# Expert-loop activations transposed by DMA as 16-bit halves, with a separate buffer for the second norm's rows

A Trainium2 kernel in raw Bass, reviewed for correctness before it was run.

## The reference

~~~python
import numpy as np
import jax
import jax.numpy as jnp
def _softmax(x, axis=-1):
    return jax.nn.softmax(x, axis=axis)
def _gelu(x):
    return jax.nn.gelu(x, approximate=True)
def _silu(x):
    return jax.nn.silu(x)
def _sigmoid(x):
    return jax.nn.sigmoid(x)
def _layernorm(x, axis=-1, eps=1e-05):
    m = jnp.mean(x, axis=axis, keepdims=True)
    v = jnp.var(x, axis=axis, keepdims=True)
    return (x - m) / jnp.sqrt(v + eps)
def _scatter_add(tgt, idx, src, axis=0):
    return tgt.at[idx].add(src)
def _segment_sum(src, seg, n):
    return jax.ops.segment_sum(src, seg, n)
kernel_name = 'mk_adaln_d1_jaxref_r8_2445a7'
def setup_inputs(seed: int=0):
    np.random.seed(seed)
    _w = jnp.asarray
    def _L0_attn_setup():
        import jax, jax.numpy as jnp
        import numpy as np
        EPS = 1e-15
        HEAD_DIM = 32
        PAD_VAL = 1.0
        key = jax.random.key(seed)
        k1, k2, k3, k4 = jax.random.split(key, 4)
        B, N, C = (2, 512, 256)
        s = 1.0 / np.sqrt(C).astype(np.float32)
        x = jax.random.normal(k1, (B, N, C), jnp.float32)
        w_qkv = jax.random.normal(k2, (3 * C, C), jnp.float32) * s
        w_proj = jax.random.normal(k3, (C, C), jnp.float32) * s
        b_proj = jax.random.normal(k4, (C,), jnp.float32) * 0.01
        return {'x': x, 'w_qkv': w_qkv, 'w_proj': w_proj, 'b_proj': b_proj}
    _L0_attn_in = _L0_attn_setup()
    def _L0_ffn_setup():
        import jax, jax.numpy as jnp
        import numpy as np
        H = 256
        M = 176
        E = 32
        TOPK = 6
        G = 8
        TOPK_G = 4
        SH = 2
        B, S = (1, 128)
        key = jax.random.key(seed)
        ks = jax.random.split(key, 9)
        sc = 0.02
        return {'x': jax.random.normal(ks[0], (B, S, H), dtype=jnp.float32), 'w_router': jax.random.normal(ks[1], (H, E), dtype=jnp.float32) * sc, 'corr_bias': jax.random.normal(ks[2], (E,), dtype=jnp.float32) * 0.1, 'gate_w': jax.random.normal(ks[3], (E, H, M), dtype=jnp.float32) * sc, 'up_w': jax.random.normal(ks[4], (E, H, M), dtype=jnp.float32) * sc, 'down_w': jax.random.normal(ks[5], (E, M, H), dtype=jnp.float32) * sc, 'sh_gate_w': jax.random.normal(ks[6], (H, M * SH), dtype=jnp.float32) * sc, 'sh_up_w': jax.random.normal(ks[7], (H, M * SH), dtype=jnp.float32) * sc, 'sh_down_w': jax.random.normal(ks[8], (M * SH, H), dtype=jnp.float32) * sc}
    _L0_ffn_in = _L0_ffn_setup()
    _L0_c = _w((lambda *s: np.random.randn(*s).astype(np.float32) * 0.05)(2, 256))
    _L0_wmod = _w((lambda *s: np.random.randn(*s).astype(np.float32) * 0.05)(256, 6 * 256) * 256 ** (-0.5))
    _d = {'L0_attn_x': _L0_attn_in['x'], 'L0_attn_w_qkv': _L0_attn_in['w_qkv'], 'L0_attn_w_proj': _L0_attn_in['w_proj'], 'L0_attn_b_proj': _L0_attn_in['b_proj'], 'L0_ffn_w_router': _L0_ffn_in['w_router'], 'L0_ffn_corr_bias': _L0_ffn_in['corr_bias'], 'L0_ffn_gate_w': _L0_ffn_in['gate_w'], 'L0_ffn_up_w': _L0_ffn_in['up_w'], 'L0_ffn_down_w': _L0_ffn_in['down_w'], 'L0_ffn_sh_gate_w': _L0_ffn_in['sh_gate_w'], 'L0_ffn_sh_up_w': _L0_ffn_in['sh_up_w'], 'L0_ffn_sh_down_w': _L0_ffn_in['sh_down_w'], 'L0_c': _L0_c, 'L0_wmod': _L0_wmod}
    _x0 = _d['L0_attn_x']
    _d['L0_attn_x'] = jax.random.normal(jax.random.fold_in(jax.random.key(seed), 1), (2, 1024, 256), dtype=_x0.dtype)
    del _x0
    return _d
def reference(L0_attn_x, L0_attn_w_qkv, L0_attn_w_proj, L0_attn_b_proj, L0_ffn_w_router, L0_ffn_corr_bias, L0_ffn_gate_w, L0_ffn_up_w, L0_ffn_down_w, L0_ffn_sh_gate_w, L0_ffn_sh_up_w, L0_ffn_sh_down_w, L0_c, L0_wmod):
    def _L0_attn_ref(x, w_qkv, w_proj, b_proj):
        import jax, jax.numpy as jnp
        import numpy as np
        EPS = 1e-15
        HEAD_DIM = 32
        PAD_VAL = 1.0
        B, N, C = x.shape
        d = HEAD_DIM
        h = C // d
        qkv = (x @ w_qkv.T).reshape(B, N, 3, C)
        q, k, v = (qkv[:, :, 0], qkv[:, :, 1], qkv[:, :, 2])
        def to_heads(t):
            return t.reshape(B, N, h, d).transpose(0, 2, 3, 1)
        q = jax.nn.relu(to_heads(q))
        k = jax.nn.relu(to_heads(k))
        v = to_heads(v)
        v_pad = jnp.pad(v, ((0, 0), (0, 0), (0, 1), (0, 0)), constant_values=PAD_VAL)
        vk = jnp.einsum('bhen,bhdn->bhed', v_pad, k)
        out = jnp.einsum('bhed,bhdn->bhen', vk, q)
        out = out[:, :, :-1] / (out[:, :, -1:] + EPS)
        out = out.reshape(B, C, N).transpose(0, 2, 1)
        return out @ w_proj.T + b_proj
    def _L0_ffn_ref(x, w_router, corr_bias, gate_w, up_w, down_w, sh_gate_w, sh_up_w, sh_down_w):
        import jax, jax.numpy as jnp
        import numpy as np
        H = 256
        M = 176
        E = 32
        TOPK = 6
        G = 8
        TOPK_G = 4
        SH = 2
        B, S = (1, 128)
        b, s, h = x.shape
        xf = x.reshape(-1, h)
        T = xf.shape[0]
        logits = xf @ w_router
        scores = jax.nn.sigmoid(logits)
        sfc = scores + corr_bias
        grp = sfc.reshape(T, G, E // G)
        top2, _ = jax.lax.top_k(grp, 2)
        group_scores = top2.sum(-1)
        _, gidx = jax.lax.top_k(group_scores, TOPK_G)
        group_mask = jax.nn.one_hot(gidx, G, dtype=jnp.float32).sum(axis=1) > 0
        score_mask = jnp.repeat(group_mask, E // G, axis=1)
        masked = jnp.where(score_mask, sfc, -jnp.inf)
        _, topk_idx = jax.lax.top_k(masked, TOPK)
        topk_w = jnp.take_along_axis(scores, topk_idx, axis=1)
        combine = jnp.zeros((T, E), dtype=x.dtype).at[jnp.arange(T)[:, None], topk_idx].add(topk_w)
        g = jnp.einsum('th,ehm->etm', xf, gate_w)
        u = jnp.einsum('th,ehm->etm', xf, up_w)
        eo = jnp.einsum('etm,emh->eth', jax.nn.silu(g) * u, down_w)
        routed = jnp.einsum('te,eth->th', combine, eo)
        shared = jax.nn.silu(xf @ sh_gate_w) * (xf @ sh_up_w) @ sh_down_w
        return (routed + shared).reshape(b, s, h)
    x = L0_attn_x
    mod = (_silu(L0_c) @ L0_wmod).reshape(L0_c.shape[0], 6, 1, -1)
    sa, ca, ga, sb, cb, gb = (mod[:, 0], mod[:, 1], mod[:, 2], mod[:, 3], mod[:, 4], mod[:, 5])
    ga = (2 * (ga >= 0) - 1) * jnp.maximum(jnp.abs(ga), 0.25)
    gb = (2 * (gb >= 0) - 1) * jnp.maximum(jnp.abs(gb), 0.25)
    h = _layernorm(x, axis=-1) * (1 + ca) + sa
    x = x + ga * _L0_attn_ref(h, L0_attn_w_qkv, L0_attn_w_proj, L0_attn_b_proj)
    h = _layernorm(x, axis=-1) * (1 + cb) + sb
    x = x + gb * _L0_ffn_ref(h, L0_ffn_w_router, L0_ffn_corr_bias, L0_ffn_gate_w, L0_ffn_up_w, L0_ffn_down_w, L0_ffn_sh_gate_w, L0_ffn_sh_up_w, L0_ffn_sh_down_w)
    return x
_drawn_inputs = setup_inputs
def setup_inputs(seed=0):
    import zlib
    import numpy as np
    out = dict(_drawn_inputs(seed))
    spreads = {}
    factors = {'L0_attn_w_qkv': 4.927,
     'L0_attn_w_proj': 4.499,
     'L0_attn_b_proj': 8.0,
     'L0_ffn_w_router': 8.0,
     'L0_ffn_corr_bias': 8.0,
     'L0_ffn_gate_w': 8.0,
     'L0_ffn_up_w': 8.0,
     'L0_ffn_down_w': 8.0,
     'L0_ffn_sh_gate_w': 8.0,
     'L0_ffn_sh_up_w': 8.0,
     'L0_ffn_sh_down_w': 8.0,
     'L0_c': 3.778,
     'L0_wmod': 3.798}
    for name, (base, spread) in spreads.items():
        noise = np.random.default_rng([zlib.crc32(name.encode()), seed]).standard_normal(out[name].shape)
        drawn = base * np.exp(spread * noise) if base else spread * noise
        out[name] = jnp.asarray(drawn.astype(out[name].dtype))
    for name, factor in factors.items():
        out[name] = (out[name] * factor).astype(out[name].dtype)
    return out
~~~

## The kernel before

This version passed the check below.

Parts that the change does not touch are left out, as marked.

~~~python
def build_block(nc, x_in, w_qkv, w_proj, b_proj, w_router, corr_bias, gate_w, up_w, down_w,
                sh_gate_w, sh_up_w, sh_down_w, cond, w_mod, out):
    import concourse.bass as bass
    from concourse import mybir
    from contextlib import ExitStack
    f32, i32, u32, bf16 = mybir.dt.float32, mybir.dt.int32, mybir.dt.uint32, mybir.dt.bfloat16
    ALU, ACT, AX = mybir.AluOpType, mybir.ActivationFunctionType, mybir.AxisListType
    P = 128
    B, N, C = x_in.shape
    T = B * N
    NT = T // P
    TB = NT // B
    GT = 4
    NG = TB // GT
    W = GT * P
    KC = C // P
    HD = 32
    NH = C // HD
    HH = NH // KC
    VE = HD + 1
    E, _, M = gate_w.shape
    M2 = 2 * M
    KD = M // 2
    SM = sh_gate_w.shape[1]
    SC = [(a, min(P, SM - a)) for a in range(0, SM, P)]
    TOPK, G, TOPG = 6, 8, 4
    EG = E // G
    NBLK = (T * TOPK - E) // P + E + 1
    TURNS = -(-NBLK // 4)
    FEWEST = T * TOPK // P // 4 - 1
    MAP_W = P + 8
    XW = C + 2 * E
    REC = E + 1
    PAIR_ROWS = T * E
    LN_EPS, DIV_EPS, GUARD = 1e-5, 1e-15, 0.25
    LOW = -1.5e38
# ... lines 37 to 39 left out
    with ctx:
        def sb(name, shape, dt=f32):
            return ctx.enter_context(nc.sbuf_tensor(name, shape, dt))
        def sem(name):
            return ctx.enter_context(nc.semaphore(name))
# ... lines 45 to 52 left out
        pair_rows = nc.dram_tensor("pair_rows", (PAIR_ROWS, XW), f32).ap()
        gb_dram = nc.dram_tensor("gate_rows", (1, B * C), f32).ap()
        x1_dram = nc.dram_tensor("x1_rows", (T, C), f32).ap()
        token_sums = [nc.dram_tensor(f"token_sums{a}", (T, C), f32).ap() for a in range(2)]
        x1_tiles = x1_dram.rearrange("(b p i) c -> p b i c", b=B, p=P)
        sums_v = [a.rearrange("(b p i) c -> p b i c", b=B, p=P) for a in token_sums]
        EARLY = 24
# ... lines 60 to 63 left out
        XH = sb("XH", [P, NT, XW])
        X = XH[:, :, 0:C]
# ... lines 66 to 114 left out
        rank = part(GT * E).rearrange("p (i e) -> p i e", i=GT)
        later = part(E * GT).rearrange("p (e i) -> p e i", e=E)
        tri = part(P // 2).bitcast(bf16)
        ones_bf = part(P // 2).bitcast(bf16)
        weighed = part(GT * TOPK * E).rearrange("p (i k e) -> p i k e", i=GT, k=TOPK)
        more = part(E * NT).rearrange("p (e n) -> p e n", e=E)
        seg = part(4 * E).rearrange("p (a e) -> p a e", a=4)
        iota_n = part(NT)
        bias_bc = part(E)
        stats = part(NT * 6).rearrange("p (i k) -> p i k", i=NT)
        mv = part(NT * 2).rearrange("p (i k) -> p i k", i=NT)
        mv2 = part(NT * 2).rearrange("p (i k) -> p i k", i=NT)
        before = part(GT * E).rearrange("p (e i) -> p e i", i=GT)
        pair = part(4 * GT * G).rearrange("p (a m h) -> p a m h", a=2, h=2)
        gs = part(TB * G).rearrange("p (i g) -> p i g", i=TB)
        gmask = part(TB * G).rearrange("p (i g) -> p i g", i=TB)
        top = part(TB * 8).rearrange("p (i k) -> p i k", i=TB)
        top_f = part(TB * 8).rearrange("p (i k) -> p i k", i=TB)
        top_i = part(TB * 8).bitcast(u32).rearrange("p (i k) -> p i k", i=TB)
        part = shared_part(tok_buf, NT * C // 2)
        R = 4
        xg = part(R * C).rearrange("p (s c) -> p s c", s=R)
        xT = part(2 * C).rearrange("p (s k n) -> p s k n", s=2, k=KC)
        aT = part(2 * 2 * P).rearrange("p (s m n) -> p s m n", s=2, m=2)
        part = shared_part(tok_buf[:, NT * C // 2:], NT * C // 2)
        yw = part(R * C).rearrange("p (s c) -> p s c", s=R)
        act_g = part(2 * M).rearrange("p (s m) -> p s m", s=2)
        act = part(2 * M).rearrange("p (s m) -> p s m", s=2)
        rec = part(R * REC).rearrange("p (s w) -> p s w", s=R)
        pair_weight = part(R)
        map_i = down[96:97, 0:2 * MAP_W + 1].bitcast(i32)
        assert KD <= 96
        gb_again = gate_up[:, 2 * NT * C:2 * NT * C + B * C].rearrange("p (b c) -> p b c", b=B)
        sums = gate_up[:, 0:2 * NT * C].rearrange("p (a i c) -> p a i c", a=2, i=NT)
        banks = [ctx.enter_context(nc.psum_tensor(f"bank{i}", [P, 512], f32)) for i in range(8)]
        filled = [sem(f"bank{i}_filled") for i in range(8)]
        drained = [sem(f"bank{i}_drained") for i in range(8)]
        ld_c, ld_mod, ld_qkv, ld_proj, ld_route, ld_sh = (sem("ld_" + n) for n in ("c", "mod", "qkv", "proj", "route", "shared"))
        ld_mod_rows = sem("ld_mod_rows")
        ld_x = [sem(f"ld_x{i}") for i in range(NT // GT)]
        ld_early, ld_late = sem("ld_early_weights"), sem("ld_late_weights")
        consts, ident_ready = sem("constants_ready"), sem("identity_ready")
        pool_passed = sem("pool_passed_waits")
        dve_own, pool_own = sem("dve_own_steps"), sem("pool_own_steps")
        var_ready, rstd_ready, xn_ready, xb_ready = (sem(n) for n in ("var_ready", "rstd_ready", "xn_ready", "xb_ready"))
        cs_ready, wpT_ready, kv_used = (
            sem(n) for n in ("csB_ready", "gated_projection_ready", "keys_values_used"))
        var2_ready, rstd2_ready, h2_ready = (sem(n) for n in ("var2_ready", "rstd2_ready", "h2_ready"))
        x1_stored = [sem(f"x1_stored{g}") for g in range(NT // GT)]
        x1_back = sem("x1_back")
        sel_ready, recs_ready, dispatched = (sem(n) for n in ("chosen_ready", "rows_ready", "rows_dispatched"))
        zeros_ready, sums_clear, heads_clear = sem("zeros_ready"), sem("token_sums_clear"), sem("segment_heads_clear")
        dest_ready = sem("destinations_ready")
        sh_stored = [sem(f"shared_rows_stored{s}") for s in range(2)]
        mapf_ready = sem("map_columns_ready")
        gb_ready, gb_stored, gb_back = sem("gate_rows_ready"), sem("gate_rows_stored"), sem("gate_rows_back")
        rec_loaded = [sem(f"block_records_loaded{s}") for s in range(R)]
        x_loaded = [sem(f"block_rows_loaded{s}") for s in range(R)]
        weight_ready = sem("pair_weight_ready")
        scattered = [sem(f"scattered{s}") for s in range(R)]
        x_turned, xT_copied, gu_done, silu_done, act_done, act_turned, aT_copied, y_done, y_scaled = (
            sem(n) for n in ("x_turned", "xT_copied", "gate_up_done", "silu_done", "act_done", "act_turned", "aT_copied", "y_done", "y_scaled"))
        OT = 2
        POOL_ADDS = (1, 3, 5, 6)
        fetched = [sem(f"sums_fetched{g}") for g in range(NT // OT)]
        pool_added, out_ready, stored = sem("gpsimd_sums_added"), sem("out_ready"), sem("out_stored")
        use = {}
        uses = [0] * 8
        def plan(key, bank):
            uses[bank] += 1
            use[key] = bank, uses[bank]
# ... lines 186 to 270 left out
        plan_rows(1, 1, (4, 5))
        def of(key):
            return banks[use[key][0]]
        def fill(pe, key):
# ... lines 275 to 284 left out
        def free(key):
            return drained[use[key][0]]
        def await_computed(eng, key):
            eng.wait_ge(full(key), use[key][1])
        def await_read(eng, key):
            eng.wait_ge(free(key), use[key][1])
        def wait(eng, s, value):
            if not isinstance(value, int) or value > 0:
                eng.wait_ge(s, value)
# ... lines 294 to 318 left out
        def _(sp):
# ... lines 320 to 328 left out
            for g in range(2, NT // GT):
                sp.dma_start(X[:, g * GT:(g + 1) * GT, :], x_v[:, g // NG, g % NG * GT:(g % NG + 1) * GT, :]).then_inc(ld_x[g], 16)
            sp.dma_start(router[:, :, :], w_router.rearrange("(k p) e -> p k e", p=P)).then_inc(ld_route, 16)
            sp.dma_start(bias_bc[:, :], corr_bias.partition_broadcast(P)).then_inc(ld_route, 16)
# ... lines 333 to 350 left out
            for b in range(B):
                for g in range(NG):
                    for i in range(GT - 2, GT):
                        await_read(sp, ("proj", b, g * GT + i))
                    t = b * TB + g * GT
                    sp.dma_start(x1_tiles[:, b, g * GT:(g + 1) * GT, :], X[:, t:t + GT, :]).then_inc(x1_stored[t // GT], 16)
            sp.wait_ge(h2_ready, NT)
            sp.wait_ge(gb_stored, 16)
            for m in range(2):
                sp.dma_start(dn_v[0:KD, m, :].rearrange("p (e c) -> p e c", e=E),
                             down_w[:, m * KD:(m + 1) * KD, :].rearrange("e p c -> p e c")).then_inc(ld_late, 16)
            SP = mybir.EngineType.SP
            sp.wait_ge(recs_ready, 2 * B)
            sp.wait_ge(mapf_ready, 1)
            load_gate_up(EARLY, E, ld_late)
            await_read(sp, ("map",))
            sp.wait_ge(dispatched, 16 * NT * TOPK)
            def load_rows(c, col):
                sp.dma_start(xg[:, c, :], pair_rows[bass.DynSlice(col, P, E), 0:C]).then_inc(x_loaded[c], 16)
            def load_records(c, col):
                sp.dma_start(rec[:, c, :], pair_rows[bass.DynSlice(col, P, E), C:C + REC]).then_inc(rec_loaded[c], 16)
            cols = load_values(sp, SP, 1, 0, 0)
            for c in range(R):
                load_rows(c, cols[c])
            def step(turn, last):
                cols = load_values(sp, SP, 1, turn, 0)
                for c in range(R):
                    n = R * turn + c
                    if not last:
                        sp.wait_ge(x_turned, n + 1)
                        load_rows(c, cols[c + R])
                    if first(n):
                        load_records(c, cols[c])
                    if not last or c + 1 < R:
                        if not isinstance(n, int) or n + 1 >= R:
                            sp.wait_ge(dest_ready, n + 2 - R)
                        load_records((c + 1) % R, cols[c + 1])
                if isinstance(turn, int) and turn == 0:
                    for g in range(NT // GT):
                        t = g * GT
                        sp.dma_start(X[:, t:t + GT, :], x1_tiles[:, t // TB, t % TB:t % TB + GT, :]).then_inc(x1_back, 16)
            last_turn = blocks(sp, step)
# ... lines 393 to 412 left out
        def _(pool):
            done = [0]
            def link(ins):
                done[0] += 1
                ins.then_inc(pool_own, 1)
                pool.wait_ge(pool_own, done[0])
            nc.gpsimd.memset(sh_rows[:, :, :], 0.0).then_inc(zeros_ready, 1)
            link(nc.gpsimd.memset(ident[:, :], 0.0))
# ... lines 421 to 426 left out
            def first_deviation(g):
                a, z = g * GT, (g + 1) * GT
                pool.wait_ge(var_ready, z)
                power(rstd[:, a:z], mv[:, a:z, 1], GT).then_inc(rstd_ready, 1)
            first_deviation(0)
# ... lines 432 to 450 left out
            for g in range(1, NT // GT):
                first_deviation(g)
            pool.wait_ge(wpT_ready, 1)
            for t in range(NT):
                pool.wait_ge(xn_ready, t + 1)
                nc.gpsimd.tensor_tensor(X[:, t, :], X[:, t, :], bga[:, t // TB, :], ALU.add).then_inc(xb_ready, 1)
            def second_deviation(b, g):
                a = b * TB + g * GT
                pool.wait_ge(var2_ready, a + GT)
                power(rstd2[:, a:a + GT], mv2[:, a:a + GT, 1], GT).then_inc(rstd2_ready, 1)
            def dispatch(a, z):
                for n in range(a, z):
                    t, k = n // TOPK, n % TOPK
                    pool.wait_ge(recs_ready, t // GT + 1)
                    nc.gpsimd.indirect_dma_start(
                        out=pair_rows, out_offset=bass.IndirectOffsetOnAxis(ap=rows_i[:, t, k:k + 1], axis=0),
                        in_=XH[:, t, :], in_offset=None).then_inc(dispatched, 16)
            second_deviation(0, 0)
            second_deviation(0, 1)
            pool.wait_ge(heads_clear, 16)
            dispatch(0, 25)
            second_deviation(1, 0)
            dispatch(25, 32)
            second_deviation(1, 1)
            dispatch(32, NT * TOPK)
            pool.wait_ge(sums_clear, 16)
            for s in range(2):
                pool.wait_ge(sh_stored[s], 16 * (NT // 2))
            def scatter(c, n, turns):
                pool.wait_ge(y_scaled, n + 1)
                pool.wait_ge(dest_ready, n + 1)
                wait(pool, scattered[(c - 2) % R], 16 * turns)
                pool.sem_inc(pool_passed, 1)
                nc.gpsimd.indirect_dma_start(
# ... lines 485 to 495 left out
            for g in POOL_ADDS:
                pool.wait_ge(fetched[g], 32)
                total = sums[:, 0, g * OT:(g + 1) * OT, :]
                nc.gpsimd.tensor_tensor(total, total, sums[:, 1, g * OT:(g + 1) * OT, :], ALU.add).then_inc(pool_added, 1)
        @program.scalar
        def _(act_e):
# ... lines 502 to 504 left out
            for g in range(2 * KC):
                key = ("wT", g)
                ps = await_result(act_e, key)
                n = 3 * C // 2
                nc.scalar.activation(wT[:, g // 2, (g % 2) * n:(g % 2 + 1) * n], ps[:, 0:n], ACT.Copy).then_inc(free(key), 1)
            def tokens(b, g):
                for k in range(KC):
                    key = ("hT", b, g, k)
                    ps = await_result(act_e, key)
                    if b == 0 and g == 0 and k == 0:
                        await_read(act_e, ("modT",))
                    nc.scalar.activation(hT[:, k, :], ps[:, :], ACT.Identity, bias=modT[:, k, b:b + 1],
                                         scale=modT[:, KC + k, b:b + 1]).then_inc(free(key), 1)
            def queries(b, g, k):
                key = ("q", b, g, k)
                ps = await_result(act_e, key)
                if b >= 1:
                    await_computed(act_e, ("o", b - 1, (g + 1) * GT - 1))
                nc.scalar.activation(qT[:, k, g * W:(g + 1) * W], ps[:, :], ACT.Relu).then_inc(free(key), 1)
            def head(b, g):
# ... lines 525 to 527 left out
            def tile(b, i):
# ... lines 529 to 531 left out
                if t >= 2:
                    if (t - 2) % TB == TB - 1:
                        await_computed(act_e, ("vk", (t - 2) // TB, KC - 1))
                    else:
                        act_e.wait_ge(kv_used, t - 1 - (t - 2) // TB)
# ... lines 537 to 539 left out
                nc.scalar.activation(vv[:, t % 2, :, 0:HD], ps[:, C:2 * C].rearrange("p (h e) -> p h e", h=NH),
                                     ACT.Copy).then_inc(free(key), 1)
            def tiles(b, g):
                for i in range(g * GT, (g + 1) * GT):
                    tile(b, i)
            def attend(b):
                for i in range(TB):
                    key = ("oT", b, i)
                    ps = await_result(act_e, key)
                    if i >= 2:
                        await_computed(act_e, ("proj", b, i - 2))
                    nc.scalar.activation(oT[:, i % 2], ps[:, 0:C].rearrange("p (k n) -> p k n", k=KC),
                                         ACT.Copy).then_inc(free(key), 1)
                    if b == 0:
                        beside(i + 1)
# ... lines 555 to 563 left out
            def turned(b, g):
                for k in range(KC):
                    key = ("h2T", b, g, k)
                    ps = await_result(act_e, key)
                    nc.scalar.activation(h2T[:, b, k, g * W:(g + 1) * W], ps[:, :], ACT.Copy).then_inc(free(key), 1)
            def scores(b, g):
                key = ("router", b, g)
                ps = await_result(act_e, key)
                t = b * TB + g * GT
                nc.scalar.activation(score_cols[:, t:t + GT, :], ps[:, 0:GT * E].rearrange("p (i e) -> p i e", i=GT),
                                     ACT.Sigmoid).then_inc(free(key), 1)
            def hidden(b, g):
                for m, (a, n) in enumerate(SC):
                    key = ("sg", b, g, m)
                    ps = await_result(act_e, key)
                    if (b, g) != (0, 0) and m == 0:
                        await_computed(act_e, ("sd", b, g * GT - 1) if g else ("sd", b - 1, TB - 1))
                    nc.scalar.activation(sT[0:n, m, :], ps[0:n, :], ACT.Silu).then_inc(free(key), 1)
            def shared_rows(b, g):
                for i in range(g * GT, (g + 1) * GT):
                    t = b * TB + i
                    key = ("sd", b, i)
                    ps = await_result(act_e, key)
                    if t == 0:
                        act_e.wait_ge(sums_clear, 16)
                        act_e.wait_ge(heads_clear, 16)
                    wait(act_e, sh_stored[t % 2], 16 * (t // 2))
                    nc.scalar.activation(sh_rows[:, t % 2, :], ps[:, 0:C], ACT.Copy).then_inc(free(key), 1)
                    await_read(act_e, key)
                    act_e.dma_start(sums_v[0][:, b, i, :], sh_rows[:, t % 2, :]).then_inc(sh_stored[t % 2], 16)
            head(0, 0)
            tiles(0, 0)
            head(0, 1)
            tiles(0, 1)
            attend(0)
            load_sigmoid()
            turned(0, 0)
            scores(0, 0)
            for i in range(GT - 1):
                tile(1, i)
            turned(0, 1)
            scores(0, 1)
            tile(1, GT - 1)
            head(1, 1)
            tiles(1, 1)
            attend(1)
            load_sigmoid()
            turned(1, 0)
            scores(1, 0)
            hidden(0, 0)
            load_sigmoid()
            turned(1, 1)
            scores(1, 1)
            shared_rows(0, 0)
            hidden(0, 1)
            shared_rows(0, 1)
            for g in range(NG):
                hidden(1, g)
                shared_rows(1, g)
            def silu(c, n):
                act_e.wait_ge(gu_done, n + 1)
                if not isinstance(n, int) or n >= 2:
                    act_e.wait_ge(act_done, n - 1)
                nc.scalar.activation(act_g[:, c % 2, :], banks[1 + c % 2][:, 0:M], ACT.Silu).then_inc(silu_done, 1)
            def copy_act(c, n):
                act_e.wait_ge(act_turned, n + 1)
                wait(act_e, y_done, n - 1)
                nc.scalar.activation(aT[0:KD, c % 2, :, :], banks[3][0:KD, 0:2 * P].rearrange("p (m n) -> p m n", m=2),
                                     ACT.Copy).then_inc(aT_copied, 1)
            def weigh(c, n):
                act_e.wait_ge(y_done, n + 1)
                act_e.wait_ge(weight_ready, n + 1)
                if not isinstance(n, int) or n >= R:
                    act_e.wait_ge(pool_passed, n - 1)
                nc.scalar.activation(yw[:, c, :], banks[4 + c % 2][:, 0:C], ACT.Copy,
                                     scale=pair_weight[:, c:c + 1]).then_inc(y_scaled, 1)
            await_read(act_e, ("map",))
            silu(0, 0)
            def step(turn, last):
# ... lines 643 to 653 left out
        def _(dve):
# ... lines 655 to 665 left out
            def link_free(ins, key):
                ins.then_inc(free(key), 1)
                await_read(dve, key)
            V = nc.vector
            def first_norm(g):
# ... lines 671 to 681 left out
            normalise(0)
            await_read(dve, ("c",))
            V.tensor_copy(csB, csT.unsqueeze(3).broadcast_to([P, KC, B, P])).then_inc(cs_ready, 1)
            ps = await_result(dve, ("modT",))
# ... lines 686 to 729 left out
            def tile_step(b, i):
# ... lines 731 to 744 left out
                if rows_here:
                    await_read(dve, rows_key)
                    statistics = mark(V.bn_stats(stats[:, t, :], X[:, t, :]))
                if heads_here:
                    after(inverse)
                    if i >= 2:
                        await_computed(dve, ("oT", b, i - 2))
                    V.tensor_tensor(o[:, i % 2, :].rearrange("p (h e) -> p h e", h=NH), heads[:, :, 0:HD],
                                    rden[:, i % 2, :].unsqueeze(2).broadcast_to([P, NH, HD]), ALU.mult).then_inc(free(heads_key), 1)
                if rows_here:
                    after(statistics)
                    V.bn_aggr(mv2[:, t, :], stats[:, t, :]).then_inc(var2_ready, 1)
            def second_norm(b, g):
                dve.wait_ge(rstd2_ready, b * NG + g + 1)
                dve.wait_ge(var2_ready, b * TB + (g + 1) * GT)
                dve.wait_ge(x1_stored[b * NG + g], 16)
                for i in range(g * GT, (g + 1) * GT):
                    t = b * TB + i
                    last = V.scalar_tensor_tensor(out=X[:, t, :], in0=X[:, t, :], scalar=mv2[:, t, 0:1],
                                                  in1=rows[:, b, 2, :], op0=ALU.subtract, op1=ALU.mult)
                link(last)
                for i in range(g * GT, (g + 1) * GT):
                    t = b * TB + i
                    V.scalar_tensor_tensor(out=X[:, t, :], in0=X[:, t, :], scalar=rstd2[:, t:t + 1],
                                           in1=rows[:, b, 1, :], op0=ALU.mult, op1=ALU.add).then_inc(h2_ready, 1)
            def over(ap, shape, axis):
                return ap.unsqueeze(axis).broadcast_to(shape)
            def choose(b, g):
                half = slice(g * GT, (g + 1) * GT)
                t = b * TB + g * GT
                shape = [P, GT, E]
                await_read(dve, ("router", b, g))
                if b == 0 and g == 0:
                    dve.wait_ge(ld_route, 32)
# ... lines 779 to 803 left out
                else:
                    await_computed(dve, ("ranks", 0, g))
                one, compared = largest(gs, TOPG, G)
                link(compared)
# ... lines 808 to 814 left out
                compared.then_inc(sel_ready, 1)
                dve.wait_ge(sel_ready, b * NG + g + 1)
            def place(b, g):
                key = ("ranks", b, g)
# ... lines 819 to 839 left out
            def hidden(b, g):
                for m, (a, n) in enumerate(SC):
                    key = ("su", b, g, m)
                    ps = await_result(dve, key)
                    await_read(dve, ("sg", b, g, m))
                    V.tensor_tensor(sT[0:n, m, :], sT[0:n, m, :], ps[0:n, :], ALU.mult).then_inc(free(key), 1)
            attend(0)
# ... lines 847 to 886 left out
            hidden(1, 0)
            await_computed(dve, ("map",))
            link(V.memset(map_i, 0))
            link(V.tensor_copy(map_i[0:1, 2 * MAP_W:2 * MAP_W + 1], mapf[0:1, 2:3]))
            ps = await_result(dve, ("map",))
            link(V.tensor_scalar(own_expert, ps[:, 2 * P:3 * P], iota_p[:, 0:1], None, ALU.is_gt))
            link(V.scalar_tensor_tensor(out=own_expert, in0=ps[:, 3 * P:4 * P], scalar=iota_p[:, 0:1], in1=own_expert,
                                        op0=ALU.is_le, op1=ALU.max))
            link(V.scalar_tensor_tensor(out=own_expert, in0=own_expert, scalar=-float(2 * T), in1=ps[:, 0:P],
                                        op0=ALU.mult, op1=ALU.add))
            V.tensor_copy(map_i[0:1, 0:2 * MAP_W].rearrange("p (a n) -> p a n", a=2)[:, :, 1:P + 1],
                          ps[0:1, 0:2 * P].rearrange("p (a n) -> p a n", a=2)).then_inc(free(("map",)), 1)
            await_read(dve, ("map",))
            hidden(1, 1)
            def copy_x(c, n):
                dve.wait_ge(x_turned, n + 1)
                if not isinstance(n, int) or n >= 2:
                    dve.wait_ge(gu_done, n - 1)
                V.tensor_copy(xT[:, c % 2], banks[0][:, 0:C].rearrange("p (k n) -> p k n", k=KC)).then_inc(xT_copied, 1)
            def multiply(c, n):
                dve.wait_ge(silu_done, n + 1)
                if not isinstance(n, int) or n >= 2:
                    dve.wait_ge(act_turned, n - 1)
                V.tensor_tensor(act[:, c % 2, :], act_g[:, c % 2, :], banks[1 + c % 2][:, M:M2], ALU.mult).then_inc(act_done, 1)
            def pick_weight(c, turn, n):
                dve.wait_ge(rec_loaded[c], 16 * turn + 16)
                V.scalar_tensor_tensor(out=rec[:, c, 0:E], in0=iota_e[:, :], scalar=own_expert[:, bass.ds(n, 1)], in1=rec[:, c, 0:E],
                                       op0=ALU.is_equal, op1=ALU.mult,
                                       accum_out=pair_weight[:, c:c + 1]).then_inc(weight_ready, 1)
            def bound_tokens(c, n):
                if not isinstance(n, int) or n >= R:
                    dve.wait_ge(pool_passed, n - 1)
                V.scalar_tensor_tensor(out=dest[:, c:c + 1], in0=own_expert[:, bass.ds(n, 1)], scalar=-1.0,
                                       in1=rec[:, c, E:E + 1].bitcast(i32), op0=ALU.mult, op1=ALU.max).then_inc(dest_ready, 1)
            for c in range(2):
                copy_x(c, c)
            multiply(0, 0)
            def step(turn, last):
                for c in range(R):
                    n = R * turn + c
                    if not last or c + 2 < R:
                        copy_x(c, n + 2)
                    if not last or c + 1 < R:
                        multiply(c + 1, n + 1)
                    if not first(n):
                        bound_tokens((c - 1) % R, n - 1)
                    pick_weight(c, turn, n)
                    if last and c == R - 1:
                        bound_tokens(c, n)
            blocks(dve, step)
            dve.wait_ge(x1_back, 16 * (NT // GT))
            dve.wait_ge(gb_back, 16)
            for g in range(NT // OT):
                rows_g = slice(g * OT, (g + 1) * OT)
                total = sums[:, 0, rows_g, :]
                if g in POOL_ADDS:
                    dve.wait_ge(pool_added, POOL_ADDS.index(g) + 1)
                else:
                    dve.wait_ge(fetched[g], 32)
                    link(V.tensor_tensor(total, total, sums[:, 1, rows_g, :], ALU.add))
# ... lines 947 to 949 left out
        def _(pe):
# ... lines 951 to 965 left out
            pe.wait_ge(ld_mod, 16)
            await_read(pe, ("c",))
            ps = fill(pe, ("modT",))
            for j in range(2 * KC):
# ... lines 970 to 990 left out
            def drained_by(key):
                await_read(pe, key)
            def outer(b, i):
                t = b * TB + i
                drained_by(("kv", b, i))
                for k in range(KC):
                    if i == 0:
                        wait(pe, drained[6 + k], use[("vk", b, k)][1] - 1)
                    last = mm(of(("vk", b, k))[:, 0:HH * VE], kk[:, t % 2, k * P:(k + 1) * P],
                              vv[:, t % 2, k * HH:(k + 1) * HH, :], start=i == 0, stop=i == TB - 1)
# ... lines 1001 to 1004 left out
            def tokens(b, g):
# ... lines 1006 to 1008 left out
                for i in range(GT):
                    t = b * TB + g * GT + i
                    pe.wait_ge(xn_ready, t + 1)
                    for k in range(KC):
                        last = turn(of(keys[k])[:, i * P:(i + 1) * P], xn[:, t, k * P:(k + 1) * P])
                        if i == GT - 1:
                            last.then_inc(full(keys[k]), 1)
            def queries(b, g, m):
                for k in range(KC):
# ... lines 1018 to 1078 left out
                if i == 6:
                    queries(1, 0, 1)
            def turn_h2(b, g):
                keys = [("h2T", b, g, k) for k in range(KC)]
                for k in range(KC):
                    fill(pe, keys[k])
                for i in range(GT):
                    pe.wait_ge(h2_ready, b * TB + g * GT + i + 1)
                    for k in range(KC):
                        last = turn(of(keys[k])[:, i * P:(i + 1) * P], X[:, b * TB + g * GT + i, k * P:(k + 1) * P])
                        if i == GT - 1:
                            last.then_inc(full(keys[k]), 1)
            def route(b, g):
                key = ("router", b, g)
                fill(pe, key)
                if b == 0 and g == 0:
                    pe.wait_ge(ld_route, 32)
                for k in range(KC):
                    drained_by(("h2T", b, g, k))
                for i in range(GT):
                    a = (g * GT + i) * P
                    for k in range(KC):
                        last = mm(of(key)[:, i * E:(i + 1) * E], h2T[:, b, k, a:a + P], router[:, k, :],
                                  start=k == 0, stop=k == KC - 1)
                last.then_inc(full(key), 1)
            def ranks(b, g):
                pe.wait_ge(sel_ready, b * NG + g + 1)
                key = ("ranks", b, g)
                ps = fill(pe, key)
# ... lines 1108 to 1115 left out
            def hidden(b, g):
                if b == 0 and g == 0:
                    pe.wait_ge(ld_sh, 16 * (2 + len(SC)))
                for m, (a, n) in enumerate(SC):
                    for s, name in enumerate(("sg", "su")):
# ... lines 1121 to 1175 left out
            ps = fill(pe, ("map",))
            mm(ps[:, 0:P], mapf[:, 0:1].broadcast_to([P, P]), ident[:, :], start=True, stop=True)
            mm(ps[0:1, P:2 * P], mapf[:, 1:2], ident[:, :], start=True, stop=True)
            for a in range(2):
                last = mm(ps[:, (2 + a) * P:(3 + a) * P], mapf[:, 3 + a:4 + a].broadcast_to([P, P]), ident[:, :],
                          start=True, stop=True)
            last.then_inc(full(("map",)), 1)
            shared_rows(1, 0)
            hidden(1, 1)
            shared_rows(1, 1)
            for bank in range(8):
                pe.wait_ge(drained[bank], uses[bank])
            pe.wait_ge(ld_early, 16 * EARLY // 8 * 2 * KC)
            pe.wait_ge(ld_late, 16 * (2 + 2 * KC))
            def turn_x(s, n, turn):
                pe.wait_ge(x_loaded[s], 16 * (turn + 1))
                wait(pe, xT_copied, n)
                for k in range(KC):
                    last = nc.tensor.transpose(banks[0][:, k * P:(k + 1) * P], xg[:, s, k * P:(k + 1) * P], ident[:, :])
                last.then_inc(x_turned, 1)
            def gate_and_up(c, n, e):
                pe.wait_ge(xT_copied, n + 1)
                for k in range(KC):
                    last = mm(banks[1 + c % 2][:, 0:M2], xT[:, c % 2, k, :],
                              gate_up[:, bass.ds(e * (KC * M2) + k * M2, M2)], start=k == 0, stop=k == KC - 1)
                last.then_inc(gu_done, 1)
            def turn_act(c, n):
                pe.wait_ge(act_done, n + 1)
                wait(pe, aT_copied, n)
                for m in range(2):
                    last = nc.tensor.transpose(banks[3][0:KD, m * P:(m + 1) * P], act[:, c % 2, m * KD:(m + 1) * KD], ident[:, :])
                last.then_inc(act_turned, 1)
            def down_rows(c, n, e):
                pe.wait_ge(aT_copied, n + 1)
                wait(pe, y_scaled, n - 1)
                for m in range(2):
                    last = mm(banks[4 + c % 2][:, 0:C], aT[0:KD, c % 2, m, :],
                              down[0:KD, bass.ds(e * C + m * E * C, C)], start=m == 0, stop=m == 1)
                last.then_inc(y_done, 1)
            PE = mybir.EngineType.PE
            experts = load_values(pe, PE, 0, 0, 0)
            for c in range(2):
                turn_x(c, c, 0)
            for c in range(2):
                gate_and_up(c, c, experts[c])
            def step(turn, last):
                experts = load_values(pe, PE, 0, turn, -1)
                for c in range(R):
                    n = R * turn + c
                    if not last or c + 2 < R:
                        turn_x((c + 2) % R, n + 2, turn + (c + 2) // R)
                    turn_act(c, n)
                    if not first(n):
                        down_rows((c - 1) % R, n - 1, experts[c])
                    if not last or c + 2 < R:
                        gate_and_up(c, n + 2, experts[c + 3])
                    if last and c == R - 1:
                        down_rows(c, n, experts[c + 1])
            blocks(pe, step)
_INS = ['L0_attn_x', 'L0_attn_w_qkv', 'L0_attn_w_proj', 'L0_attn_b_proj', 'L0_ffn_w_router', 'L0_ffn_corr_bias',
        'L0_ffn_gate_w', 'L0_ffn_up_w', 'L0_ffn_down_w', 'L0_ffn_sh_gate_w', 'L0_ffn_sh_up_w', 'L0_ffn_sh_down_w',
        'L0_c', 'L0_wmod']
def kernel(**inputs):
    import numpy as _np
    import concourse.bacc as _bacc
    from concourse import mybir as _mybir
    from concourse.bass_utils import run_bass_kernel_spmd as _run
    nc = _bacc.Bacc("TRN2", target_bir_lowering=False, num_devices=1)
    arrays, args = {}, []
    for name in _INS:
        a = _np.ascontiguousarray(inputs[name])
        arrays[f"in_{name}"] = a
        args.append(nc.dram_tensor(f"in_{name}", a.shape, _mybir.dt.from_np(a.dtype), kind="ExternalInput").ap())
    shape = inputs["L0_attn_x"].shape
    args.append(nc.dram_tensor("out_0", shape, _mybir.dt.float32, kind="ExternalOutput").ap())
# ... lines 1251 to 1254 left out
~~~

## The change

The expert loop used TensorE to transpose each gathered block of 128 token rows, and then copied the result out of PSUM. The new version removes that work from TensorE and PSUM bank 0. ScalarE splits each normalised fp32 row into low and high 16-bit halves before dispatch, the SP queue loads each block with a 2-byte DMA transpose, and VectorE interleaves the halves back into fp32 `xT`. The second norm now writes a four-tile buffer `h2`, so the split can write into `X` without overlapping its own source.

~~~diff
--- before.py
+++ after.py
@@ -2,9 +2,9 @@
                 sh_gate_w, sh_up_w, sh_down_w, cond, w_mod, out):
     import concourse.bass as bass
     from concourse import mybir
     from contextlib import ExitStack
-    f32, i32, u32, bf16 = mybir.dt.float32, mybir.dt.int32, mybir.dt.uint32, mybir.dt.bfloat16
+    f32, i32, u32, bf16, u16 = mybir.dt.float32, mybir.dt.int32, mybir.dt.uint32, mybir.dt.bfloat16, mybir.dt.uint16
     ALU, ACT, AX = mybir.AluOpType, mybir.ActivationFunctionType, mybir.AxisListType
     P = 128
     B, N, C = x_in.shape
     T = B * N
@@ -120,8 +120,9 @@
         more = part(E * NT).rearrange("p (e n) -> p e n", e=E)
         seg = part(4 * E).rearrange("p (a e) -> p a e", a=4)
         iota_n = part(NT)
         bias_bc = part(E)
+        h2 = part(GT * C).rearrange("p (i c) -> p i c", i=GT)
         stats = part(NT * 6).rearrange("p (i k) -> p i k", i=NT)
         mv = part(NT * 2).rearrange("p (i k) -> p i k", i=NT)
         mv2 = part(NT * 2).rearrange("p (i k) -> p i k", i=NT)
         before = part(GT * E).rearrange("p (e i) -> p e i", i=GT)
@@ -132,9 +133,9 @@
         top_f = part(TB * 8).rearrange("p (i k) -> p i k", i=TB)
         top_i = part(TB * 8).bitcast(u32).rearrange("p (i k) -> p i k", i=TB)
         part = shared_part(tok_buf, NT * C // 2)
         R = 4
-        xg = part(R * C).rearrange("p (s c) -> p s c", s=R)
+        x_halves = part(R * C).bitcast(u16).rearrange("p (s q n) -> p s q n", s=R, q=2 * KC)
         xT = part(2 * C).rearrange("p (s k n) -> p s k n", s=2, k=KC)
         aT = part(2 * 2 * P).rearrange("p (s m n) -> p s m n", s=2, m=2)
         part = shared_part(tok_buf[:, NT * C // 2:], NT * C // 2)
         yw = part(R * C).rearrange("p (s c) -> p s c", s=R)
@@ -158,9 +159,10 @@
         dve_own, pool_own = sem("dve_own_steps"), sem("pool_own_steps")
         var_ready, rstd_ready, xn_ready, xb_ready = (sem(n) for n in ("var_ready", "rstd_ready", "xn_ready", "xb_ready"))
         cs_ready, wpT_ready, kv_used = (
             sem(n) for n in ("csB_ready", "gated_projection_ready", "keys_values_used"))
-        var2_ready, rstd2_ready, h2_ready = (sem(n) for n in ("var2_ready", "rstd2_ready", "h2_ready"))
+        var2_ready, rstd2_ready, h2_ready, split_ready = (
+            sem(n) for n in ("var2_ready", "rstd2_ready", "h2_ready", "halves_ready"))
         x1_stored = [sem(f"x1_stored{g}") for g in range(NT // GT)]
         x1_back = sem("x1_back")
         sel_ready, recs_ready, dispatched = (sem(n) for n in ("chosen_ready", "rows_ready", "rows_dispatched"))
         zeros_ready, sums_clear, heads_clear = sem("zeros_ready"), sem("token_sums_clear"), sem("segment_heads_clear")
@@ -171,10 +173,10 @@
         rec_loaded = [sem(f"block_records_loaded{s}") for s in range(R)]
         x_loaded = [sem(f"block_rows_loaded{s}") for s in range(R)]
         weight_ready = sem("pair_weight_ready")
         scattered = [sem(f"scattered{s}") for s in range(R)]
-        x_turned, xT_copied, gu_done, silu_done, act_done, act_turned, aT_copied, y_done, y_scaled = (
-            sem(n) for n in ("x_turned", "xT_copied", "gate_up_done", "silu_done", "act_done", "act_turned", "aT_copied", "y_done", "y_scaled"))
+        xT_joined, gu_done, silu_done, act_done, act_turned, aT_copied, y_done, y_scaled = (
+            sem(n) for n in ("xT_joined", "gate_up_done", "silu_done", "act_done", "act_turned", "aT_copied", "y_done", "y_scaled"))
         OT = 2
         POOL_ADDS = (1, 3, 5, 6)
         fetched = [sem(f"sums_fetched{g}") for g in range(NT // OT)]
         pool_added, out_ready, stored = sem("gpsimd_sums_added"), sem("out_ready"), sem("out_stored")
@@ -365,9 +367,9 @@
             load_gate_up(EARLY, E, ld_late)
             await_read(sp, ("map",))
             sp.wait_ge(dispatched, 16 * NT * TOPK)
             def load_rows(c, col):
-                sp.dma_start(xg[:, c, :], pair_rows[bass.DynSlice(col, P, E), 0:C]).then_inc(x_loaded[c], 16)
+                sp.dma_start_transpose(x_halves[:, c], pair_rows[bass.DynSlice(col, P, E), 0:C].bitcast(u16)).then_inc(x_loaded[c], 16)
             def load_records(c, col):
                 sp.dma_start(rec[:, c, :], pair_rows[bass.DynSlice(col, P, E), C:C + REC]).then_inc(rec_loaded[c], 16)
             cols = load_values(sp, SP, 1, 0, 0)
             for c in range(R):
@@ -376,11 +378,12 @@
                 cols = load_values(sp, SP, 1, turn, 0)
                 for c in range(R):
                     n = R * turn + c
                     if not last:
-                        sp.wait_ge(x_turned, n + 1)
+                        sp.wait_ge(xT_joined, n + 1)
                         load_rows(c, cols[c + R])
                     if first(n):
+                        await_read(sp, ("su", B - 1, NG - 1, len(SC) - 1))
                         load_records(c, cols[c])
                     if not last or c + 1 < R:
                         if not isinstance(n, int) or n + 1 >= R:
                             sp.wait_ge(dest_ready, n + 2 - R)
@@ -461,8 +464,9 @@
             def dispatch(a, z):
                 for n in range(a, z):
                     t, k = n // TOPK, n % TOPK
                     pool.wait_ge(recs_ready, t // GT + 1)
+                    pool.wait_ge(split_ready, (t // GT + 1) * GT)
                     nc.gpsimd.indirect_dma_start(
                         out=pair_rows, out_offset=bass.IndirectOffsetOnAxis(ap=rows_i[:, t, k:k + 1], axis=0),
                         in_=XH[:, t, :], in_offset=None).then_inc(dispatched, 16)
             second_deviation(0, 0)
@@ -571,8 +575,15 @@
                 ps = await_result(act_e, key)
                 t = b * TB + g * GT
                 nc.scalar.activation(score_cols[:, t:t + GT, :], ps[:, 0:GT * E].rearrange("p (i e) -> p i e", i=GT),
                                      ACT.Sigmoid).then_inc(free(key), 1)
+            def split(b, g):
+                for i in range(GT):
+                    t = b * TB + g * GT + i
+                    act_e.wait_ge(h2_ready, t + 1)
+                    nc.scalar.activation(X[:, t, :].bitcast(u16).rearrange("p (h c) -> p h c", h=2),
+                                         h2[:, i, :].bitcast(u16).rearrange("p (c h) -> p h c", h=2),
+                                         ACT.Copy).then_inc(split_ready, 1)
             def hidden(b, g):
                 for m, (a, n) in enumerate(SC):
                     key = ("sg", b, g, m)
                     ps = await_result(act_e, key)
@@ -598,23 +609,27 @@
             attend(0)
             load_sigmoid()
             turned(0, 0)
             scores(0, 0)
+            split(0, 0)
             for i in range(GT - 1):
                 tile(1, i)
             turned(0, 1)
             scores(0, 1)
+            split(0, 1)
             tile(1, GT - 1)
             head(1, 1)
             tiles(1, 1)
             attend(1)
             load_sigmoid()
             turned(1, 0)
             scores(1, 0)
+            split(1, 0)
             hidden(0, 0)
             load_sigmoid()
             turned(1, 1)
             scores(1, 1)
+            split(1, 1)
             shared_rows(0, 0)
             hidden(0, 1)
             shared_rows(0, 1)
             for g in range(NG):
@@ -762,11 +777,15 @@
                     t = b * TB + i
                     last = V.scalar_tensor_tensor(out=X[:, t, :], in0=X[:, t, :], scalar=mv2[:, t, 0:1],
                                                   in1=rows[:, b, 2, :], op0=ALU.subtract, op1=ALU.mult)
                 link(last)
+                if b or g:
+                    dve.wait_ge(split_ready, b * TB + g * GT)
+                    for k in range(KC):
+                        await_computed(dve, ("h2T", b, 0, k) if g else ("h2T", b - 1, NG - 1, k))
                 for i in range(g * GT, (g + 1) * GT):
                     t = b * TB + i
-                    V.scalar_tensor_tensor(out=X[:, t, :], in0=X[:, t, :], scalar=rstd2[:, t:t + 1],
+                    V.scalar_tensor_tensor(out=h2[:, i % GT, :], in0=X[:, t, :], scalar=rstd2[:, t:t + 1],
                                            in1=rows[:, b, 1, :], op0=ALU.mult, op1=ALU.add).then_inc(h2_ready, 1)
             def over(ap, shape, axis):
                 return ap.unsqueeze(axis).broadcast_to(shape)
             def choose(b, g):
@@ -897,13 +916,14 @@
             V.tensor_copy(map_i[0:1, 0:2 * MAP_W].rearrange("p (a n) -> p a n", a=2)[:, :, 1:P + 1],
                           ps[0:1, 0:2 * P].rearrange("p (a n) -> p a n", a=2)).then_inc(free(("map",)), 1)
             await_read(dve, ("map",))
             hidden(1, 1)
-            def copy_x(c, n):
-                dve.wait_ge(x_turned, n + 1)
+            def join_x(s, c, n, turn):
+                dve.wait_ge(x_loaded[s], 16 * (turn + 1))
                 if not isinstance(n, int) or n >= 2:
                     dve.wait_ge(gu_done, n - 1)
-                V.tensor_copy(xT[:, c % 2], banks[0][:, 0:C].rearrange("p (k n) -> p k n", k=KC)).then_inc(xT_copied, 1)
+                V.tensor_copy(xT[:, c % 2].bitcast(u16).rearrange("p k (n h) -> p h k n", h=2),
+                              x_halves[:, s].rearrange("p (h k) n -> p h k n", h=2)).then_inc(xT_joined, 1)
             def multiply(c, n):
                 dve.wait_ge(silu_done, n + 1)
                 if not isinstance(n, int) or n >= 2:
                     dve.wait_ge(act_turned, n - 1)
@@ -918,15 +938,15 @@
                     dve.wait_ge(pool_passed, n - 1)
                 V.scalar_tensor_tensor(out=dest[:, c:c + 1], in0=own_expert[:, bass.ds(n, 1)], scalar=-1.0,
                                        in1=rec[:, c, E:E + 1].bitcast(i32), op0=ALU.mult, op1=ALU.max).then_inc(dest_ready, 1)
             for c in range(2):
-                copy_x(c, c)
+                join_x(c, c, c, 0)
             multiply(0, 0)
             def step(turn, last):
                 for c in range(R):
                     n = R * turn + c
                     if not last or c + 2 < R:
-                        copy_x(c, n + 2)
+                        join_x((c + 2) % R, c, n + 2, turn + (c + 2) // R)
                     if not last or c + 1 < R:
                         multiply(c + 1, n + 1)
                     if not first(n):
                         bound_tokens((c - 1) % R, n - 1)
@@ -1084,9 +1104,9 @@
                     fill(pe, keys[k])
                 for i in range(GT):
                     pe.wait_ge(h2_ready, b * TB + g * GT + i + 1)
                     for k in range(KC):
-                        last = turn(of(keys[k])[:, i * P:(i + 1) * P], X[:, b * TB + g * GT + i, k * P:(k + 1) * P])
+                        last = turn(of(keys[k])[:, i * P:(i + 1) * P], h2[:, i, k * P:(k + 1) * P])
                         if i == GT - 1:
                             last.then_inc(full(keys[k]), 1)
             def route(b, g):
                 key = ("router", b, g)
@@ -1186,16 +1206,10 @@
             for bank in range(8):
                 pe.wait_ge(drained[bank], uses[bank])
             pe.wait_ge(ld_early, 16 * EARLY // 8 * 2 * KC)
             pe.wait_ge(ld_late, 16 * (2 + 2 * KC))
-            def turn_x(s, n, turn):
-                pe.wait_ge(x_loaded[s], 16 * (turn + 1))
-                wait(pe, xT_copied, n)
-                for k in range(KC):
-                    last = nc.tensor.transpose(banks[0][:, k * P:(k + 1) * P], xg[:, s, k * P:(k + 1) * P], ident[:, :])
-                last.then_inc(x_turned, 1)
             def gate_and_up(c, n, e):
-                pe.wait_ge(xT_copied, n + 1)
+                pe.wait_ge(xT_joined, n + 1)
                 for k in range(KC):
                     last = mm(banks[1 + c % 2][:, 0:M2], xT[:, c % 2, k, :],
                               gate_up[:, bass.ds(e * (KC * M2) + k * M2, M2)], start=k == 0, stop=k == KC - 1)
                 last.then_inc(gu_done, 1)
@@ -1214,17 +1228,13 @@
                 last.then_inc(y_done, 1)
             PE = mybir.EngineType.PE
             experts = load_values(pe, PE, 0, 0, 0)
             for c in range(2):
-                turn_x(c, c, 0)
-            for c in range(2):
                 gate_and_up(c, c, experts[c])
             def step(turn, last):
                 experts = load_values(pe, PE, 0, turn, -1)
                 for c in range(R):
                     n = R * turn + c
-                    if not last or c + 2 < R:
-                        turn_x((c + 2) % R, n + 2, turn + (c + 2) // R)
                     turn_act(c, n)
                     if not first(n):
                         down_rows((c - 1) % R, n - 1, experts[c])
                     if not last or c + 2 < R:
~~~

## The check

The check is the build for the chip, then a run in the instruction-level simulator with its race detector on. The run must end, and the outputs must be finite and agree with the reference within bounds. The ways it can end:

A. it passes
B. a data race: two accesses to the same memory (SBUF, PSUM or DRAM) that nothing orders, a PSUM bank conflict among them
C. a semaphore race: a wait that different increments can meet, or an increment or clear that is not ordered with a wait and can change what the wait sees
D. deadlock or hang: instructions wait on each other for ever, whether the build finds the cycle, the simulator stops, or the run times out
E. NaN or inf turns up in an output or on the way
F. wrong values: finite, but they differ from the reference by more than the check allows
G. a read of memory that was never written or still holds another tile's data, or an access out of bounds
H. the build refuses the kernel: no space, an operand or instruction that the hardware rules do not allow, or a check of the builder such as low-precision accumulation
I. the chip stops the program with an error

## The review, before the run

**Layout.** `split` writes `X` as `(h c)` from `h2` as `(c h)`, so a row is 256 low halves followed by 256 high halves. Transposing [128, 512] into `x_halves[:, c]` [128, 4, 128] should put column q·128+p at [p, q], with q = 2h+k. `join_x` reads `(h k) n` and writes `k (n h)`, which restores fp32 exactly, provided the 3-D output has that order. Each row piece is 256 bytes and the partition count is 128. The dtype is two bytes and SP is a hardware queue, so the conditions on the Trainium skill's page "DMA: Bandwidth & Descriptors" hold. Less certain is whether the builder accepts `.bitcast(u16)` on a `DynSlice` source inside a transpose.

**Numerics.** ScalarE's `ACT.Copy` takes u16 through fp32. Values up to 65535 are below 2^24, so they are exact.

**`h2` reuse.** Writers of the next group wait `split_ready >= b*TB + g*GT` (4, 8, 12) and both `h2T` fills of the previous group. That covers both readers, ScalarE and TensorE. Safe.

**`X`.** `split` waits `h2_ready >= t+1`, so VectorE's read of `X[:, t]` is finished. Dispatch waits `(t // GT + 1) * GT` splits, and tiles split in order 0..15. Safe.

**Loop counts.**
- `join_x` for block n waits `x_loaded[s] >= 16*(turn+1)`. In the step, s = (c+2)%4 and the turn advances for c ≥ 2, which is right.
- It waits `gu_done >= n-1`, so block n-2 has left that `xT` half.
- SP reloads slot c only after `xT_joined >= n+1`, so no later load can satisfy an earlier wait.
- VectorE joins n+2 at step n, TensorE consumes it at step n, and SP issued its load at step n-2. No cycle there.

**Overlays in `tok_buf`.** `x_halves` takes exactly the old `xg` space, under the same `await_read(sp, ("map",))`. `rec` lies in the other half. It lost the ordering through TensorE's all-banks-drained wait, and gained `await_read(sp, ("su", B - 1, NG - 1, ...))`. The first join also follows VectorE's `hidden(1, 1)`. Safe.

**Deadlock.** `second_norm(0,1)` now needs `split(0,0)`, which follows `scores(0,0)`. That holds if TensorE routes (0,0) before turning h2 (0,1), and ScalarE's order suggests it does. The same shape repeats for (1,1). `dispatch(0,25)` needs 8 splits, all of which come before `second_deviation(1,0)` is needed.

**Least trusted: the lifetime of `h2`.** It sits among the routing scratch (`rank`, `seg`, `stats`), 1024 fp32 wide. That scratch appears to overlay the late gate/up weights, because SP runs `load_gate_up(EARLY, E, ld_late)` only after `recs_ready` 4 and `mapf_ready` 1.
- Neither wait names `split_ready`, and `split(1,1)` reads `h2` after `scores(1,1)`.
- Dispatch does wait for the splits, but SP waits for `dispatched` only after the load.
- The order I can see rests on VectorE's `hidden(0,1)` coming before `mapf_ready`: it waits on ScalarE's sg work, which is issued after `split(1,1)`. That stretch of VectorE code is not shown. If the map is finished first, another order is needed, or this is a race.

**Second doubt.** Two low halves read as fp32 have an all-ones exponent about once in 256. The fp32 indirect DMA of `XH[:, t, :]` therefore carries NaN patterns into `pair_rows`. No arithmetic reads them as fp32, so only a finiteness check on DMA traffic would object.

**Third doubt.** 1024 more words must fit the shared scratch. The shown items total about 2600 and the late weights span 8·704 = 5632, so there is room unless hidden items take more than about 2000.

Chances: A 43%, B 23%, C 1%, D 5%, E 9%, F 5%, G 2%, H 11%, I 1%.

Forecast: A

## The result

The version produced NaN or inf.

~~~text
NonfiniteError: XH has 63 nan elements, 0.15380859375%
~~~

## The repair

A later version passed the same check. Against the failing version:

~~~diff
--- before.py
+++ after.py
@@ -461,20 +461,20 @@
                 a = b * TB + g * GT
                 pool.wait_ge(var2_ready, a + GT)
                 power(rstd2[:, a:a + GT], mv2[:, a:a + GT, 1], GT).then_inc(rstd2_ready, 1)
             def dispatch(a, z):
                 for n in range(a, z):
                     t, k = n // TOPK, n % TOPK
                     pool.wait_ge(recs_ready, t // GT + 1)
                     pool.wait_ge(split_ready, (t // GT + 1) * GT)
                     nc.gpsimd.indirect_dma_start(
-                        out=pair_rows, out_offset=bass.IndirectOffsetOnAxis(ap=rows_i[:, t, k:k + 1], axis=0),
-                        in_=XH[:, t, :], in_offset=None).then_inc(dispatched, 16)
+                        out=pair_rows.bitcast(i32), out_offset=bass.IndirectOffsetOnAxis(ap=rows_i[:, t, k:k + 1], axis=0),
+                        in_=XH[:, t, :].bitcast(i32), in_offset=None).then_inc(dispatched, 16)
             second_deviation(0, 0)
             second_deviation(0, 1)
             pool.wait_ge(heads_clear, 16)
             dispatch(0, 25)
             second_deviation(1, 0)
             dispatch(25, 32)
             second_deviation(1, 1)
             dispatch(32, NT * TOPK)
             pool.wait_ge(sums_clear, 16)
~~~

## Why

**The fault.** `split` fills the row part of `X` with 16-bit halves through a u16 view:

`X[:, t, :].bitcast(u16).rearrange("p (h c) -> p h c", h=2)`

After it, each row holds 256 low halves and then 256 high halves. `X` is a slice of `XH`, which `sb` allocates as f32. The dispatch then reads the same bytes without a view, `in_=XH[:, t, :]`, so the simulator takes them as fp32 numbers.

**The arithmetic.** The first 128 words of a row are made of two low halves each. The upper half of such a word is the low 16 bits of some element's mantissa, and its bits 14 to 7 stand where fp32 keeps the exponent. If those bits are close to random, all eight are ones in 1 word of 256, and the word reads as NaN (or, very rarely, inf).

One tile has 128 · 128 = 16384 such words, so about 64 NaN are expected. The other 128 words of a row have the high half of an ordinary finite number on top, so they read as finite.

**The message.** It reports 63 NaN, and 63 / 0.0015380859375 = 40960 elements. With XW = C + 2E = 320, `XH[:, t, :]` has 128 · 320 = 40960 elements. The size fits the source operand of one dispatch, and the count fits the estimate of 64. The tensor named is `XH`, not `pair_rows`, so the source side is what was refused.

**Order of events.** `h2` is written, `split` writes the halves, `split_ready` reaches the wait in `dispatch`, and GpSimd issues the indirect DMA. The `split` write itself raised nothing, presumably because its type is an integer. The message does not name the tile. Since about 64 NaN are expected in every tile, the first dispatch, n = 0 with t = 0, is the likely one.

**The repair.** It changes both operands of the dispatch: `out=pair_rows.bitcast(i32)` and `in_=XH[:, t, :].bitcast(i32)`. The element size stays 4 bytes, so the row width and the row offsets stay the same, and the same bytes move.

Both sides have to change. With unequal types the DMA would convert values instead of copying bits, which would destroy the halves (one side alone: not run). The records in the last columns travel as bits too and arrive unchanged.

This puts right a wrong type and does not alter any value. The NaN were never numbers of the computation, and no engine did arithmetic on them. The repaired version passed the whole check, outputs included, so the halves reach `xT` intact through `load_rows`, which already has `.bitcast(u16)`, and `join_x`.

**Not involved.** The waits on `split_ready`, the reuse and placement of `h2`, the transposing load, `join_x` and the new `await_read(sp, ("su", ...))` are the same in the failing and the passing version.

**Not settled.** The tile number is not shown. Nor does any run show whether the check tests every DMA source or only some.

## On a chip

Probably only the checker objects. Source and destination had the same type, so this is a plain copy, and the Trainium skill's page "DMA: Bandwidth & Descriptors" describes the default operation as a memcpy, with a cast where the two types differ. No chip run of the fp32 form is shown.

## The review in hindsight

The review named the cause but chose another letter. Its second doubt has the mechanism and the rate: "Two low halves read as fp32 have an all-ones exponent about once in 256. The fp32 indirect DMA of `XH[:, t, :]` therefore carries NaN patterns into `pair_rows`."

The sentence after it also holds: "No arithmetic reads them as fp32, so only a finiteness check on DMA traffic would object." The step that went wrong is the weight put on it: E got 9%, as if a DMA operand were probably not tested. Nothing had shown that, and letter E of the check counts NaN that turns up "in an output or on the way".

Carrying the rate one step further would have helped: 16384 words per tile at 1 in 256 is about 64 NaN, in each of 96 dispatches. That makes failure all but certain if the source is tested at all.

The code also gave a sign. `split`, `load_rows` and `join_x` all retype the halves with `bitcast(u16)` or a u16 tensor, and the dispatch is the one access that still declares them f32.

The place it trusted least, the lifetime of `h2`, is unchanged in the version that passed with the race detector on.

## What to carry to other kernels

When a change stores split halves or other raw bit patterns in a float tensor, list every later access of those bytes, DMA sources and destinations included, and check that each is typed as an integer. Where VectorE or ScalarE takes them through fp32, check also that the integer values stay below 2^24, as 16-bit halves do. Words with a random low mantissa half on top, read as fp32, give a NaN about once in 256, so a tile of thousands of such words is all but sure to contain some. Retype both ends of a copy together, because unequal types turn the copy into a cast.
